# A change to a kernel

A Trainium2 kernel in Tile. Each change is traced through the code before it is run; then its result is given, and at the end why.

## The inputs

From the reference program:

~~~python
kernel_name = 'mk_decoder_preln_d1_seqx_r8_2adb53'
~~~

The reference program's inputs, by name, type and shape:

~~~text
x: float32 [32, 64, 512]
ctx_4096: float32 [32, 64, 512]
pos_BxS2: int32 [32, 64]
mask_BxSxS2_ik0: int32 [32, 64, 64]
L0_attn_in_proj_w: float32 [512, 2048]
L0_attn_conv_w: float32 [1024, 4]
L0_attn_conv_b: float32 [1024]
L0_attn_x_proj_w: float32 [64, 1024]
L0_attn_dt_proj_w: float32 [1024, 32]
L0_attn_dt_bias: float32 [1024]
L0_attn_A_log: float32 [1024, 16]
L0_attn_D_param: float32 [1024]
L0_attn_out_proj_w: float32 [512, 1024]
L0_attn_dt_ln_w: float32 [32]
L0_attn_B_ln_w: float32 [16]
L0_attn_C_ln_w: float32 [16]
L0_xattn_Wq: float32 [512, 4096]
L0_xattn_Wk: float32 [512, 1024]
L0_xattn_Wv: float32 [512, 1024]
L0_xattn_Wo: float32 [4096, 512]
L0_ffn_A_w: float32 [512, 512]
L0_ffn_B_w: float32 [512, 512]
L0_ffn_Wq_w: float32 [16, 512]
L0_ffn_keys: float32 [64, 16]
~~~

## The kernel

This version passes the check below. Parts that the changes do not touch are left out, as marked.

~~~python
import math
from contextlib import ExitStack
import concourse.bass as bass
import concourse.tile as tile
from concourse import mybir
from concourse.masks import make_identity
from concourse._compat import with_exitstack
F32 = mybir.dt.float32
F32R = mybir.dt.float32r
I32 = mybir.dt.int32
AF = mybir.ActivationFunctionType
ALU = mybir.AluOpType
AX = mybir.AxisListType
PSUM = bass.MemoryType.PSUM
DRAM = bass.MemoryType.DRAM
P = 128
NB = 32
S = 64
D = 512
T = NB * S
DIN = 1024
NST = 16
DTR = 32
KT = D // P
CH = DIN // P
HEADS = 32
KVH = 8
HD = 128
NEXP = 64
RANK = 8
LOGSET = "natural_log_exp_and_others"
GM = 256
NBM = GM // S
NTM = GM // P
NBLK = GM // 32
NE = 6
# ... lines 37 to 42 stand in the diff
NTA = GA // P
@with_exitstack
def decoder_kernel(
    ctx: ExitStack,
    tc: tile.TileContext,
    x,
    ctxT,
    pos,
    mask,
    w_in,
    conv_w,
    conv_b,
    w_x,
    w_dt,
    a_log,
    d_par,
    w_out,
    ln_w,
    w_q,
    w_k,
    w_v,
    w_o,
    f_a,
    f_b,
    f_r,
    f_k,
    rope_tab,
    out,
):
    nc = tc.nc
    PE, DVE, ACT, POOL, SP = nc.tensor, nc.vector, nc.scalar, nc.gpsimd, nc.sync
    dram = ctx.enter_context(tc.tile_pool(name="dram", bufs=1, space=DRAM))
    x1_d = dram.tile([T, D], F32, name="x1_d")
    const = ctx.enter_context(tc.tile_pool(name="const", bufs=1))
    ident = const.tile([P, P], F32, name="ident")
    make_identity(nc, ident)
    ACT.preload_act_table_set(LOGSET)
    def rsqrt_newton(pool, ms, n, tag):
        lg = pool.tile([P, n], F32, tag=tag + "_lg", name=tag + "_lg")
        ACT.activation(lg, ms, AF.Ln)
        r0 = pool.tile([P, n], F32, tag=tag + "_r0", name=tag + "_r0")
        ACT.activation(r0, lg, AF.Exp, scale=-0.5)
        t = pool.tile([P, n], F32, tag=tag + "_t", name=tag + "_t")
        DVE.tensor_tensor(t, r0, r0, ALU.mult)
        DVE.tensor_tensor(t, t, ms, ALU.mult)
        DVE.tensor_scalar(t, t, -0.5, 1.5, ALU.mult, ALU.add)
        r = pool.tile([P, n], F32, tag=tag + "_r", name=tag + "_r")
        DVE.tensor_tensor(r, r0, t, ALU.mult)
        return r
    def layernorm(pool, xts, tag):
        n = len(xts)
        mv = pool.tile([P, n, 2], F32, tag=tag + "_mv", name=tag + "_mv")
        for j, xt in enumerate(xts):
            st = pool.tile([P, 6], F32, tag=tag + "_st", name=tag + "_st")
            DVE.bn_stats(st, xt)
            DVE.bn_aggr(mv[:, j, :], st)
        var = pool.tile([P, n], F32, tag=tag + "_var", name=tag + "_var")
        DVE.tensor_scalar(var, mv[:, :, 1], 1e-5, None, ALU.add)
        rstd = rsqrt_newton(pool, var, n, tag)
        return mv, rstd
    def mamba():
        with ExitStack() as mctx:
            wp = mctx.enter_context(tc.tile_pool(name="m_w", bufs=1))
            p1 = mctx.enter_context(tc.tile_pool(name="m_p1", bufs=1))
            p2 = mctx.enter_context(tc.tile_pool(name="m_p2", bufs=2))
            ep = mctx.enter_context(tc.tile_pool(name="m_e", bufs=NE))
            ps_s = mctx.enter_context(tc.tile_pool(name="m_ps_s", bufs=2, space=PSUM))
            ps_m = mctx.enter_context(tc.tile_pool(name="m_ps_m", bufs=2, space=PSUM))
            ps_t = mctx.enter_context(tc.tile_pool(name="m_ps_t", bufs=2, space=PSUM))
            nw = DTR + 2 * NST
            wx = wp.tile([P, CH, nw], F32, name="wx")
            SP.dma_start(wx, w_x)
            wdt = wp.tile([DTR + 1, DIN], F32, name="wdt")
            SP.dma_start(wdt, w_dt)
            cw = wp.tile([P, CH, 4], F32, name="cw")
            SP.dma_start(cw, conv_w)
            cb = wp.tile([P, CH], F32, name="cb")
            SP.dma_start(cb, conv_b)
            dp = wp.tile([P, CH], F32, name="dp")
            SP.dma_start(dp, d_par)
            lnw = wp.tile([P, nw], F32, name="lnw")
            SP.dma_start(lnw, ln_w.unsqueeze(0).broadcast_to([P, nw]))
            alog = wp.tile([P, CH * NST], F32, name="alog")
            SP.dma_start(alog, a_log)
            a_neg = wp.tile([P, CH * NST], F32, name="a_neg")
            ACT.activation(a_neg, alog, AF.Exp)
            DVE.tensor_scalar(a_neg, a_neg, -1.0, -1e-25, ALU.mult, ALU.min)
            identr = wp.tile([P, P], F32R, name="identr")
            ACT.activation(identr, ident, AF.Copy)
            sel = wp.tile([P, 4, 4, 32], F32, name="sel")
            for q in range(4):
                for i in range(4):
                    POOL.tensor_scalar(
                        sel[:, q, i, :], ident[:, q * 32 : (q + 1) * 32], 1.0, None, ALU.mult
                    )
            delta = wp.tile([P, 32], F32, name="delta")
            DVE.tensor_tensor(delta, ident[:, 0:32], ident[:, 32:64], ALU.add)
            DVE.tensor_tensor(delta, delta, ident[:, 64:96], ALU.add)
            DVE.tensor_tensor(delta, delta, ident[:, 96:128], ALU.add)
            dtrT2 = []
            for i in range(2):
                t = wp.tile([DTR + 1, GM], F32, name=f"dtrT{i}")
                POOL.memset(t[DTR : DTR + 1, :], 1.0)
                dtrT2.append(t)
            class G:
                pass
            def front(g):
                v = G()
                v.g = g
                v.yt = []
                r0 = g * GM
                xts = []
                for j in range(NTM):
                    xt = p1.tile([P, D], F32, tag=f"xt{j}", name="xt", bufs=1)
                    SP.dma_start(xt, x[r0 + j * P : r0 + (j + 1) * P, :])
                    xts.append(xt)
                mv, rstd = layernorm(p2, xts, "mln")
                xnT = p2.tile([P, KT, GM], F32, tag="xnT", name="xnT", bufs=1)
                for j in range(NTM):
                    xn = p2.tile([P, D], F32, tag="ab", name="xn", bufs=1)
                    DVE.tensor_scalar(
                        xn, xts[j], mv[:, j, 0:1], rstd[:, j : j + 1], ALU.subtract, ALU.mult
                    )
                    pt = ps_t.tile([P, KT, P], F32, tag="pt", name="pt")
                    for k in range(KT):
                        PE.transpose(pt[:, k, :], xn[:, k * P : (k + 1) * P], ident)
                    ACT.activation(xnT[:, :, j * P : (j + 1) * P], pt, AF.Copy)
# ... lines 170 to 173 left out
                for c2 in range(CH):
                    pm = ps_m.tile([P, 2, NBM, S], F32, tag="pm", name="pm")
                    for h in range(2):
                        c = 2 * c2 + h
                        wi = p2.tile([P, KT, P], F32, tag="wi", name="wi", bufs=3)
                        SP.dma_start(wi, w_in[c])
                        for k in range(KT):
                            PE.matmul(
# ... lines 182 to 185 left out
                                stop=(k == KT - 1),
                            )
                    if c2 >= CH // 2:
                        ACT.activation(
                            xz[:, 2 * c2 : 2 * c2 + 2, :].rearrange("p h t -> p (h t)"),
                            pm.rearrange("p h b t -> p (h b t)"),
                            AF.Copy,
# ... lines 193 to 196 left out
                    for h in range(2):
                        c = 2 * c2 + h
                        acc = xz[:, c, :].rearrange("p (b t) -> p b t", t=S)
                        ACT.activation(
                            acc,
# ... lines 202 to 204 left out
                            scale=cw[:, c, 3:4],
                        )
                        for k in range(3):
                            sh = 3 - k
                            DVE.scalar_tensor_tensor(
                                acc[:, :, sh:],
                                pm[:, h, :, : S - sh],
                                cw[:, c, k : k + 1],
                                acc[:, :, sh:],
                                ALU.mult,
                                ALU.add,
# ... lines 216 to 220 left out
                pp = ps_t.tile([P, NTM, nw], F32, tag="pt", name="pp")
                for j in range(NTM):
                    for c in range(CH):
                        PE.matmul(
# ... lines 225 to 252 left out
                pd = ps_t.tile([DTR, NTM, P], F32, tag="pt", name="pd")
# ... lines 254 to 256 left out
                pc = ps_t.tile([NST, NTM, P], F32, tag="pt", name="pc")
# ... lines 258 to 266 left out
                for b in range(NBM // 2):
# ... lines 268 to 271 left out
                    v.crep.append(cr)
                pb = ps_t.tile([P, NTM, 4, NST], F32, tag="pt", name="pb")
                for j in range(NTM):
                    for q in range(4):
                        PE.matmul(
                            pb[:, j, q, :],
                            sel[:, q].rearrange("p a b -> p (a b)"),
                            ssm[:, j, DTR : DTR + NST],
# ... lines 280 to 282 left out
                bst = p2.tile([P, NBLK, NST], F32R, tag="bst", name="bst")
                pbv = pb.rearrange("p j q n -> p (j q) n")
                ACT.activation(bst, pbv, AF.Copy)
                DVE.tensor_tensor(
                    bst[64:128], pbv[64:128], bst[64:128].bitcast(F32), ALU.subtract
                )
                v.dgs = []
                for bk in range(NBLK):
                    dg = p2.tile([P, NST, 32], F32R, tag="dg", name="dg", bufs=12)
                    DVE.tensor_tensor(
                        dg,
                        bst[:, bk, :].bitcast(F32).unsqueeze(2).broadcast_to([P, NST, 32]),
                        delta.unsqueeze(1).broadcast_to([P, NST, 32]),
                        ALU.mult,
                    )
                    v.dgs.append(dg)
                yield v
            def prep(v, c2):
                pdt = ps_m.tile([P, 2, GM], F32, tag="pm", name="pdt")
                for h in range(2):
                    c = 2 * c2 + h
                    PE.matmul(
# ... lines 305 to 312 left out
                ACT.activation(ab, ab, AF.Exp, scale=-1.0)
                w1 = p2.tile([P, 2, GM], F32, tag="w1", name="w1", bufs=1)
                DVE.tensor_scalar(w1, ab, 1.0, None, ALU.add)
                lg = p2.tile([P, 2, GM], F32, tag="lg", name="lg", bufs=1)
                ACT.activation(lg, w1, AF.Ln)
                DVE.scalar_tensor_tensor(ab, w1, -1.0, ab, ALU.add, ALU.subtract)
                DVE.tensor_tensor(lg, lg, ab, ALU.subtract)
                dt = p2.tile([P, 2, GM], F32, tag="dt", name="dt")
                DVE.scalar_tensor_tensor(dt, pdt, 0.0, lg, ALU.max, ALU.add)
                dtx = p2.tile([P, 2, GM], F32, tag="w1", name="dtx", bufs=1)
                DVE.tensor_tensor(dtx, dt, v.xc[:, 2 * c2 : 2 * c2 + 2, :], ALU.mult)
                DVE.memset(dt.rearrange("p h (b t) -> p (h b) t", t=S)[:, :, 0:1], 1.0e28)
                hl = p2.tile([P, 2 * NBLK, 2, 2, 32], F32R, tag="hl", name="hl", bufs=1)
                dtxv = (
                    dtx.rearrange("p h (b t) -> p (h b) t", t=32)
                    .unsqueeze(2)
                    .broadcast_to([P, 2 * NBLK, 2, 32])
                )
                ACT.activation(hl[:, :, :, 0, :], dtxv, AF.Copy)
                DVE.tensor_tensor(
                    hl[:, :, :, 1, :], dtxv, hl[:, :, :, 0, :].bitcast(F32), ALU.subtract
                )
                sts = []
                for h in range(2):
                    st = p2.tile([P, NBLK, P], F32R, tag="st", name="st", bufs=NSTK)
                    for b4 in range(NBLK // 4):
                        pst = ps_t.tile([P, 4, P], F32R, tag="pt", name="pst")
                        for i in range(4):
                            src = hl[:, h * NBLK + b4 * 4 + i]
                            PE.transpose(
                                pst[:, i, :], src.rearrange("p a b t -> p (a b t)"), identr
                            )
                        ACT.activation(st[:, b4 * 4 : b4 * 4 + 4, :], pst.bitcast(F32), AF.Copy)
                    sts.append(st)
                return dt, sts
            def scan(v, c2, dt, sts):
                for h in range(2):
# ... lines 350 to 352 left out
                    for o in range(2):
                        e = ep.tile([P, NBM, 8, S], F32, tag="e", name="e")
                        for n in range(8):
                            ci = c * NST + o * 8 + n
                            ACT.activation(
                                e[:, :, n, :],
                                dt[:, h, :].rearrange("p (b t) -> p b t", t=S),
                                AF.Exp,
                                scale=a_neg[:, ci : ci + 1],
                            )
                        for b2 in range(NBM // 2):
                            pss = ps_s.tile([P, 2, 8, S], F32, tag="pss", name="pss")
                            for bb in range(2):
                                for u in range(2):
                                    bk = 4 * b2 + 2 * bb + u
                                    PE.matmul(
                                        pss[:, bb, :, u * 32 : u * 32 + 32],
# ... lines 370 to 375 left out
                            sc = DVE.tensor_tensor_scan(
# ... lines 377 to 380 left out
                                ALU.mult,
                                ALU.add,
                            )
                        for b2 in range(NBM // 2):
                            POOL.tensor_tensor(
# ... lines 386 to 388 left out
                                ALU.mult,
                            )
                        es.append(e)
# ... lines 392 to 394 left out
                    POOL.dma_start(
                        out=es[0].rearrange("p b n t -> p (b n t)"),
                        in_=es[1].rearrange("p b n t -> p (b n t)"),
                        accum_op=ALU.add,
                    )
                    def fin(v=v, c=c, e0=es[0]):
                        ys = p2.tile([P, NBM, S], F32, tag="ys", name="ys")
                        DVE.tensor_reduce(ys, e0.rearrange("p b n t -> p b t n"), AX.X, ALU.add)
                        ysf = ys.rearrange("p b t -> p (b t)")
                        DVE.scalar_tensor_tensor(
                            ysf, v.xc[:, c, :], dp[:, c : c + 1], ysf, ALU.mult, ALU.add
                        )
                        yt = p2.tile([P, GM], F32, tag="yt", name="yt", bufs=9)
                        DVE.tensor_tensor(yt, ysf, v.zs[:, c, :], ALU.mult)
                        v.yt.append(yt)
                        if c == CH - 1:
                            back(v.g, v)
                    pend.append(fin)
            def back(g, v):
                r0 = g * GM
                pos_ = [ps_m.tile([P, D], F32, tag="pm", name="po") for _ in range(NTM)]
                for c in range(CH):
                    wo = p2.tile([P, D], F32, tag="wo", name="wo", bufs=3)
                    SP.dma_start(wo, w_out[c])
                    for j in range(NTM):
                        PE.matmul(
                            pos_[j],
                            v.yt[c][:, j * P : (j + 1) * P],
                            wo,
# ... lines 424 to 426 left out
                for j in range(NTM):
                    xr = p2.tile([P, D], F32, tag="xr", name="xr", bufs=1)
                    SP.dma_start(xr, x[r0 + j * P : r0 + (j + 1) * P, :])
                    DVE.tensor_tensor(xr, pos_[j], xr, ALU.add)
                    SP.dma_start(x1_d[r0 + j * P : r0 + (j + 1) * P, :], xr)
            ng = T // GM
            npair = CH // 2
            pend = []
            vs = {}
            for v in front(0):
                vs[0] = v
            nxt = prep(vs[0], 0)
            gen = iter(())
            for k in range(ng * npair):
                g, c2 = divmod(k, npair)
                if c2 == 0 and g + 1 < ng:
                    gen = front(g + 1)
                cur = nxt
                if k + 1 < ng * npair:
                    g1, c1 = divmod(k + 1, npair)
                    if c1 == 0:
                        for vs[g1] in gen:
                            pass
                    nxt = prep(vs[g1], c1)
                scan(vs[g], c2, *cur)
                for _ in range(FP):
                    vs[g + 1] = next(gen, vs.get(g + 1))
            while pend:
                pend.pop(0)()
# ... lines 456 to 523 stand in the diff
                    cs = p2.tile([P, 2 * HD], F32, tag="cs", name="cs")
                    POOL.indirect_dma_start(
                        out=cs,
                        out_offset=None,
                        in_=rope_tab,
                        in_offset=bass.IndirectOffsetOnAxis(ap=pi[:, 0:1], axis=0),
                    )
# ... lines 531 to 701 stand in the diff
                    DVE.max(m1, sc)
                    s2 = p2.tile([P, NEXP], F32, tag="s2", name="s2")
                    DVE.match_replace(s2, m1, sc, -3.0e38)
                    m2 = p2.tile([P, 8], F32, tag="m2", name="m2")
                    DVE.max(m2, s2)
                    DVE.match_replace(s2, m2, s2, -3.0e38)
                    DVE.tensor_scalar(s2, s2, -3.0e38, None, ALU.is_equal)
                    DVE.tensor_scalar(sc, sc, m1[:, 0:1], None, ALU.subtract)
                    ACT.activation(sc, sc, AF.Exp)
                    DVE.tensor_tensor(sc, sc, s2, ALU.mult)
                    gs = p2.tile([P, 1], F32, tag="gs", name="gs")
                    DVE.tensor_reduce(gs, sc, AX.X, ALU.add)
                    DVE.reciprocal(gs, gs)
# ... lines 715 to 727 stand in the diff
                        pz.rearrange("p (e r) -> p e r", r=RANK),
                        sc.unsqueeze(2).broadcast_to([P, NEXP, RANK]),
                        ALU.mult,
                    )
                    pt = ps_t.tile([P, KT, P], F32, tag="pt", name="ptz")
# ... lines 733 to 746 stand in the diff
def _layout(np, i):
    def c(a):
        return np.ascontiguousarray(a)
    def slabs(w, n):
        k = w.shape[0] // P
        return c(w.reshape(k, P, -1, n).transpose(2, 1, 0, 3))
    def rows(w):
        return c(w.reshape(-1, P, w.shape[1]).transpose(1, 0, 2))
    def chan(v):
        return c(v.reshape(CH, P, -1).transpose(1, 0, 2).reshape(P, -1))
    a = {}
    a["x"] = c(i["x"].reshape(T, D))
    a["ctxT"] = c(i["ctx_4096"].reshape(T, D).T)
    a["pos"] = c(i["pos_BxS2"].reshape(T))
    a["mask"] = c(i["mask_BxSxS2_ik0"].transpose(1, 0, 2))
    a["w_in"] = slabs(i["L0_attn_in_proj_w"], P)
    a["conv_w"] = c(i["L0_attn_conv_w"].reshape(CH, P, 4).transpose(1, 0, 2))
    a["conv_b"] = chan(i["L0_attn_conv_b"])
    a["w_x"] = rows(i["L0_attn_x_proj_w"].T)
    a["w_dt"] = c(np.concatenate([i["L0_attn_dt_proj_w"].T, i["L0_attn_dt_bias"][None]], 0))
    a["a_log"] = chan(i["L0_attn_A_log"])
    a["d_par"] = chan(i["L0_attn_D_param"])
    a["w_out"] = c(i["L0_attn_out_proj_w"].T.reshape(CH, P, D))
    a["ln_w"] = np.concatenate(
        [i["L0_attn_dt_ln_w"], i["L0_attn_B_ln_w"], i["L0_attn_C_ln_w"]]
    )
    a["w_q"] = slabs(i["L0_xattn_Wq"], HD)
# ... lines 774 to 781 stand in the diff
        np.float32(1.0)
        / np.float32(10000.0) ** (np.arange(0, HD, 2, dtype=np.float32) / np.float32(HD))
# ... lines 784 to 790 stand in the diff
    import concourse.bacc as _bacc
    from concourse.bass_utils import run_bass_kernel_spmd as _run
    laid = _layout(_np, {k: _np.asarray(v) for k, v in inputs.items()})
    nc = _bacc.Bacc("TRN2", target_bir_lowering=False, num_devices=1)
    arrays, args = {}, []
    for name, a in laid.items():
        arrays[f"in_{name}"] = a
        args.append(
            nc.dram_tensor(
                f"in_{name}", a.shape, mybir.dt.from_np(a.dtype), kind="ExternalInput"
            ).ap()
        )
    args.append(nc.dram_tensor("out_0", (T, D), F32, kind="ExternalOutput").ap())
    with tile.TileContext(nc) as tc:
        decoder_kernel(tc, *args)
    r = _run(nc, [arrays], core_ids=[0])
    return r.results[0]["out_0"].reshape(_OUT_SHAPE)
~~~

## The check

Each version is built for the chip and then run in the instruction-level simulator with its race detector on. The run must end, and the outputs must be finite and agree with the reference within bounds. A version can fail by a data race, a semaphore race, a deadlock, NaN or inf, wrong values, a read of memory that it has not written, or a refusal by the build. The simulator fills memory that was never written with NaN and refuses most reads of bytes that still belong to an earlier tile. Tile gives a tile its slot at its first write; tiles of one tag take their slots in the order in which the code first writes them, while other ready work may be reordered; a deadlock over slots is found when the kernel is built. The race detector takes semaphore waits and drains, with what follows from them, as order. Queue order serves between TensorE's matmuls and transposes, except in the row-tile case below; on another engine it does not order a compute instruction's write after an earlier compute instruction's read, whatever the distance. It also counts as data races, when nothing orders them, two engines on one PSUM bank and 32-partition quadrant, reads included; two matmuls from different row tiles of one tiling mode into one bank and quadrant; and two Pool instructions in which different Q7 cores both read or both write the same 16 partitions, the cores being counted from each operand's start partition. A wait on an engine's compute instruction covers its earlier compute instructions. Most reads of SBUF or PSUM bytes last written under another tensor's name are refused, padding included.

## Change 1, to the kernel above

~~~diff
--- before.py
+++ after.py
@@ -37,6 +37,7 @@
 LAG = 1
 LAG_O = 1
 NSTK = 3
+NWO = 7
 FP = 2
 GA = 512
 NBA = GA // S
@@ -456,68 +457,80 @@
     def attention():
         with ExitStack() as actx:
             wp = actx.enter_context(tc.tile_pool(name="a_w", bufs=1))
-            p1 = actx.enter_context(tc.tile_pool(name="a_p1", bufs=1))
             p2 = actx.enter_context(tc.tile_pool(name="a_p2", bufs=2))
-            p3 = actx.enter_context(tc.tile_pool(name="a_p3", bufs=3))
             ps_q = actx.enter_context(tc.tile_pool(name="a_ps_q", bufs=2, space=PSUM))
             ps_s = actx.enter_context(tc.tile_pool(name="a_ps_s", bufs=2, space=PSUM))
             ps_t = actx.enter_context(tc.tile_pool(name="a_ps_t", bufs=1, space=PSUM))
             ps_v = actx.enter_context(tc.tile_pool(name="a_ps_v", bufs=2, space=PSUM))
             ps_o = actx.enter_context(tc.tile_pool(name="a_ps_o", bufs=1, space=PSUM))
-            fa = wp.tile([P, KT, D], F32, name="fa")
-            SP.dma_start(fa, f_a)
-            fb = wp.tile([P, KT, D], F32, name="fb")
-            SP.dma_start(fb, f_b)
-            fr = wp.tile([P, KT, NST], F32, name="fr")
-            SP.dma_start(fr, f_r)
             fk = wp.tile([NST, NEXP], F32, name="fk")
             SP.dma_start(fk, f_k)
             neg = wp.tile([P, 1], F32, name="neg")
             DVE.memset(neg, -1e9 * math.sqrt(HD))
             SCALE = 1.0 / math.sqrt(HD)
-            def split(pool, src, shape, tag, bufs, lo_engine, psum_src=False):
-                hi = pool.tile(shape, F32R, tag=tag + "h", name=tag + "h", bufs=bufs)
-                lo = pool.tile(shape, F32R, tag=tag + "l", name=tag + "l", bufs=bufs)
+            def split(src, shape, tag, bufs, lo_engine):
+                hi = p2.tile(shape, F32R, tag=tag + "h", name=tag + "h", bufs=bufs)
+                lo = p2.tile(shape, F32R, tag=tag + "l", name=tag + "l", bufs=bufs)
                 ACT.activation(hi, src, AF.Copy)
                 lo_engine.tensor_tensor(lo, src, hi.bitcast(F32), ALU.subtract)
                 return hi, lo
             def load_split(src, shape, tag, bufs):
-                stg = p2.tile(shape, F32, tag="stg", name="stg", bufs=4)
+                stg = p2.tile(shape, F32, tag="stg", name="stg", bufs=3)
                 SP.dma_start(stg, src)
-                return split(p2, stg, shape, tag, bufs, POOL)
-            for g in range(T // GA):
-                r0 = g * GA
-                b0 = g * NBA
-                accs = []
-                for j in range(NTA):
-                    a = p1.tile([P, D], F32, tag=f"acc{j}", name="acc")
-                    SP.dma_start(a, x1_d[r0 + j * P : r0 + (j + 1) * P, :])
-                    accs.append(a)
-                mv, rstd = layernorm(p2, accs, "aln")
-                xh = p1.tile([P, KT, GA], F32R, tag="xh", name="xh")
-                xl = p1.tile([P, KT, GA], F32R, tag="xl", name="xl")
-                ch = p1.tile([P, KT, GA], F32R, tag="ch", name="ch")
-                cl = p1.tile([P, KT, GA], F32R, tag="cl", name="cl")
+                return split(stg, shape, tag, bufs, POOL)
+            frs = wp.tile([P, KT, NST], F32, name="frs")
+            SP.dma_start(frs, f_r)
+            frh = wp.tile([P, KT, NST], F32R, name="frh")
+            frl = wp.tile([P, KT, NST], F32R, name="frl")
+            ACT.activation(frh, frs, AF.Copy)
+            DVE.tensor_tensor(frl, frs, frh.bitcast(F32), ALU.subtract)
+            def mm3(o, lh, ll, rh, rl, first, last):
+                PE.matmul(o, lh, rh, start=first, stop=False)
+                PE.matmul(o, lh, rl, start=False, stop=False)
+                PE.matmul(o, ll, rh, start=False, stop=last)
+            class G:
+                pass
+            def normed_T(v, tag):
+                mv, rstd = layernorm(p2, v.accs, tag)
+                hi = p2.tile([P, KT, GA], F32R, tag="xh", name="xh", bufs=2)
+                lo = p2.tile([P, KT, GA], F32R, tag="xl", name="xl", bufs=2)
                 for j in range(NTA):
                     xn = p2.tile([P, D], F32, tag="t1", name="xn", bufs=2)
                     DVE.tensor_scalar(
-                        xn, accs[j], mv[:, j, 0:1], rstd[:, j : j + 1], ALU.subtract, ALU.mult
+                        xn, v.accs[j], mv[:, j, 0:1], rstd[:, j : j + 1], ALU.subtract, ALU.mult
                     )
                     pt = ps_t.tile([P, KT, P], F32, tag="pt", name="pt")
                     for k in range(KT):
                         PE.transpose(pt[:, k, :], xn[:, k * P : (k + 1) * P], ident)
                     js = slice(j * P, (j + 1) * P)
-                    ACT.activation(xh[:, :, js], pt, AF.Copy)
-                    DVE.tensor_tensor(xl[:, :, js], pt, xh[:, :, js].bitcast(F32), ALU.subtract)
-                    stg = p2.tile([P, KT, P], F32, tag="stg", name="stgc", bufs=4)
+                    ACT.activation(hi[:, :, js], pt, AF.Copy)
+                    DVE.tensor_tensor(lo[:, :, js], pt, hi[:, :, js].bitcast(F32), ALU.subtract)
+                return hi, lo
+            def prelim(g):
+                v = G()
+                v.g = g
+                r0 = g * GA
+                b0 = g * NBA
+                v.accs = []
+                for j in range(NTA):
+                    a = p2.tile([P, D], F32, tag=f"acc{j}", name="acc", bufs=2)
+                    SP.dma_start(a, x1_d[r0 + j * P : r0 + (j + 1) * P, :])
+                    v.accs.append(a)
+                v.ch = p2.tile([P, KT, GA], F32R, tag="ch", name="ch", bufs=1)
+                v.cl = p2.tile([P, KT, GA], F32R, tag="cl", name="cl", bufs=1)
+                for j in range(NTA):
+                    js = slice(j * P, (j + 1) * P)
+                    stg = p2.tile([P, KT, P], F32, tag="stg", name="stgc", bufs=3)
                     SP.dma_start(
                         stg,
                         ctxT[:, r0 + j * P : r0 + (j + 1) * P].rearrange("(k p) t -> p k t", p=P),
                     )
-                    ACT.activation(ch[:, :, js], stg, AF.Copy)
-                    POOL.tensor_tensor(cl[:, :, js], stg, ch[:, :, js].bitcast(F32), ALU.subtract)
-                cosT = p1.tile([P, GA], F32, tag="cosT", name="cosT")
-                sinT = p1.tile([P, GA], F32, tag="sinT", name="sinT")
+                    ACT.activation(v.ch[:, :, js], stg, AF.Copy)
+                    POOL.tensor_tensor(
+                        v.cl[:, :, js], stg, v.ch[:, :, js].bitcast(F32), ALU.subtract
+                    )
+                v.cosT = p2.tile([P, GA], F32, tag="cosT", name="cosT", bufs=2)
+                v.sinT = p2.tile([P, GA], F32, tag="sinT", name="sinT", bufs=2)
                 for j in range(NTA):
                     pi = p2.tile([P, 1], I32, tag="pi", name="pi")
                     SP.dma_start(pi, pos[r0 + j * P : r0 + (j + 1) * P].unsqueeze(1))
@@ -531,171 +544,178 @@
                     pt = ps_t.tile([P, KT, P], F32, tag="pt", name="pcs")
                     for i in range(2):
                         PE.transpose(pt[:, i, :], cs[:, i * HD : (i + 1) * HD], ident)
-                    ACT.activation(cosT[:, j * P : (j + 1) * P], pt[:, 0, :], AF.Copy)
-                    ACT.activation(sinT[:, j * P : (j + 1) * P], pt[:, 1, :], AF.Copy)
-                mk = p1.tile([P, NBA, S], I32, tag="mk", name="mk")
+                    ACT.activation(v.cosT[:, j * P : (j + 1) * P], pt[:, 0, :], AF.Copy)
+                    ACT.activation(v.sinT[:, j * P : (j + 1) * P], pt[:, 1, :], AF.Copy)
+                mk = p2.tile([P, NBA, S], I32, tag="mk", name="mk", bufs=1)
                 for h in range(2):
                     SP.dma_start(mk[64 * h : 64 * h + 64], mask[:, b0 : b0 + NBA, :])
-                mz = p1.tile([P, NBA, S], I32, tag="mz", name="mz")
-                DVE.tensor_scalar(mz, mk, 0, None, ALU.is_equal)
-                def mm3(o, lh, ll, rh, rl, first, last):
-                    PE.matmul(o, lh, rh, start=first, stop=False)
-                    PE.matmul(o, lh, rl, start=False, stop=False)
-                    PE.matmul(o, ll, rh, start=False, stop=last)
-                def rope(pq, outs):
-                    t1 = p2.tile([P, GA], F32, tag="t1", name="t1", bufs=2)
-                    DVE.tensor_tensor(t1, pq, cosT, ALU.mult)
-                    qs = p2.tile([P, GA], F32, tag="qs", name="qs", bufs=2)
-                    ACT.activation(qs[0:64], pq[64:128], AF.Copy)
-                    ACT.activation(qs[64:128], pq[0:64], AF.Copy)
-                    POOL.tensor_tensor(qs, qs, sinT, ALU.mult)
-                    n = GA // len(outs)
-                    for i, o in enumerate(outs):
-                        POOL.tensor_tensor(
-                            o,
-                            t1[:, i * n : (i + 1) * n].rearrange("p (b t) -> p b t", t=S),
-                            qs[:, i * n : (i + 1) * n].rearrange("p (b t) -> p b t", t=S),
-                            ALU.add,
+                v.mz = p2.tile([P, NBA, S], I32, tag="mz", name="mz", bufs=2)
+                DVE.tensor_scalar(v.mz, mk, 0, None, ALU.is_equal)
+                v.xh, v.xl = normed_T(v, "aln")
+                return v
+            def rope(v, pq, o):
+                t1 = p2.tile([P, GA], F32, tag="t1", name="t1", bufs=2)
+                DVE.tensor_tensor(t1, pq, v.cosT, ALU.mult)
+                t2 = p2.tile([P, GA], F32, tag="t2", name="t2", bufs=2)
+                DVE.tensor_tensor(t2[0:64], pq[64:128], v.sinT[64:128], ALU.mult)
+                DVE.tensor_tensor(t2[64:128], pq[0:64], v.sinT[0:64], ALU.mult)
+                POOL.tensor_tensor(
+                    o,
+                    t1.rearrange("p (b t) -> p b t", t=S),
+                    t2.rearrange("p (b t) -> p b t", t=S),
+                    ALU.add,
+                )
+            def proj(v, kv):
+                w = G()
+                if kv % 2 == 0:
+                    wv = [
+                        load_split(w_v[kv // 2, :, 2 * i : 2 * i + 2, :], [P, 2, 2 * HD], f"wv{i}", 1)
+                        for i in range(2)
+                    ]
+                    v.vt = p2.tile([P, NTA, 2 * HD], F32, tag="vt", name="vt")
+                    for j2 in range(NTA // 2):
+                        pv = ps_q.tile([P, 2, 2 * HD], F32, tag="pq", name="pv")
+                        for jj in range(2):
+                            js = slice((2 * j2 + jj) * P, (2 * j2 + jj + 1) * P)
+                            for k in range(KT):
+                                wh, wl = wv[k // 2]
+                                mm3(
+                                    pv[:, jj, :],
+                                    v.ch[:, k, js],
+                                    v.cl[:, k, js],
+                                    wh[:, k % 2, :],
+                                    wl[:, k % 2, :],
+                                    k == 0,
+                                    k == KT - 1,
+                                )
+                        ACT.activation(v.vt[:, 2 * j2 : 2 * j2 + 2, :], pv, AF.Copy)
+                w.vt = v.vt
+                w.vo = (kv % 2) * HD
+                kh, kl = load_split(w_k[kv], [P, KT, HD], "wq", 4)
+                pk = ps_q.tile([P, GA], F32, tag="pq", name="pk")
+                for k in range(KT):
+                    mm3(
+                        pk, kh[:, k, :], kl[:, k, :], v.ch[:, k, :], v.cl[:, k, :], k == 0, k == KT - 1
+                    )
+                w.kT = p2.tile([P, NBA, S], F32, tag="kT", name="kT")
+                rope(v, pk, w.kT)
+                w.qT = p2.tile([P, NBA, 4, S], F32, tag="qT", name="qT", bufs=2)
+                for h in range(4):
+                    qh, ql = load_split(w_q[kv * 4 + h], [P, KT, HD], "wq", 4)
+                    pq = ps_q.tile([P, GA], F32, tag="pq", name="pq")
+                    for k in range(KT):
+                        mm3(
+                            pq,
+                            qh[:, k, :],
+                            ql[:, k, :],
+                            v.xh[:, k, :],
+                            v.xl[:, k, :],
+                            k == 0,
+                            k == KT - 1,
                         )
-                vt = None
-                for kv in range(KVH):
-                    if kv % 2 == 0:
-                        vh, vl = load_split(w_v[kv // 2, :, 0:2, :], [P, 2, 2 * HD], "wv0", 1)
-                        vh2, vl2 = load_split(w_v[kv // 2, :, 2:4, :], [P, 2, 2 * HD], "wv1", 1)
-                        vt = p2.tile([P, NTA, 2 * HD], F32, tag="vt", name="vt")
-                        for j2 in range(NTA // 2):
-                            pv = ps_q.tile([P, 2, 2 * HD], F32, tag="pq", name="pv")
-                            for jj in range(2):
-                                js = slice((2 * j2 + jj) * P, (2 * j2 + jj + 1) * P)
-                                for k in range(KT):
-                                    wh, wl = (vh, vl) if k < 2 else (vh2, vl2)
-                                    mm3(
-                                        pv[:, jj, :],
-                                        ch[:, k, js],
-                                        cl[:, k, js],
-                                        wh[:, k % 2, :],
-                                        wl[:, k % 2, :],
-                                        k == 0,
-                                        k == KT - 1,
-                                    )
-                            ACT.activation(vt[:, 2 * j2 : 2 * j2 + 2, :], pv, AF.Copy)
-                    vo = (kv % 2) * HD
-                    kh, kl = load_split(w_k[kv], [P, KT, HD], "wq", 4)
-                    pk = ps_q.tile([P, GA], F32, tag="pq", name="pk")
-                    for k in range(KT):
-                        mm3(pk, kh[:, k, :], kl[:, k, :], ch[:, k, :], cl[:, k, :], k == 0, k == KT - 1)
-                    kT = p2.tile([P, NBA, S], F32, tag="kT", name="kT")
-                    rope(pk, [kT])
-                    qTs = [
-                        p2.tile([P, 4, 4, S], F32, tag="qT", name="qT", bufs=4)
-                        for _ in range(NBA // 4)
-                    ]
-                    wos = []
-                    for h in range(4):
-                        qh, ql = load_split(w_q[kv * 4 + h], [P, KT, HD], "wq", 4)
-                        pq = ps_q.tile([P, GA], F32, tag="pq", name="pq")
-                        for k in range(KT):
-                            mm3(pq, qh[:, k, :], ql[:, k, :], xh[:, k, :], xl[:, k, :], k == 0, k == KT - 1)
-                        rope(pq, [q[:, :, h, :] for q in qTs])
-                    for h in range(4):
-                        wos.append(load_split(w_o[kv * 4 + h], [P, D], "wo", 8))
-                    for u in range(NBA // 4):
-                        qT = qTs[u]
-                        pS = ps_s.tile([P, 2, 4, S], F32, tag="pS", name="pS")
+                    rope(v, pq, w.qT[:, :, h, :])
+                w.wos = [load_split(w_o[kv * 4 + h], [P, D], "wo", NWO) for h in range(4)]
+                return w
+            def attn(v, w):
+                for u in range(NBA // 4):
+                    pS = ps_s.tile([P, 2, 4, S], F32, tag="pS", name="pS")
+                    for pr in range(2):
+                        for b in range(4):
+                            PE.matmul(
+                                pS[:, pr, b, :],
+                                w.qT[:, u * 4 + b, 2 * pr : 2 * pr + 2, :].rearrange(
+                                    "p h t -> p (h t)"
+                                ),
+                                w.kT[:, u * 4 + b, :],
+                                start=True,
+                                stop=True,
+                            )
+                    DVE.copy_predicated(
+                        pS,
+                        v.mz[:, u * 4 : u * 4 + 4, :].unsqueeze(1).broadcast_to([P, 2, 4, S]),
+                        neg.unsqueeze(2).unsqueeze(3).broadcast_to([P, 2, 4, S]),
+                    )
+                    pS8 = pS.rearrange("p a b t -> p (a b) t")
+                    mx = p2.tile([P, 8], F32, tag="mx", name="mx")
+                    DVE.tensor_reduce(mx, pS8, AX.X, ALU.max)
+                    e = p2.tile([P, 8, S], F32, tag="e", name="e", bufs=2)
+                    DVE.tensor_tensor(
+                        e, pS8, mx.unsqueeze(2).broadcast_to([P, 8, S]), ALU.subtract
+                    )
+                    ACT.activation(e, e, AF.Exp, scale=SCALE)
+                    sm = p2.tile([P, 8], F32, tag="sm", name="sm")
+                    DVE.tensor_reduce(sm, e, AX.X, ALU.add)
+                    DVE.reciprocal(sm, sm)
+                    en = p2.tile([P, 2, 4, S], F32, tag="en", name="en", bufs=2)
+                    POOL.tensor_tensor(
+                        en.rearrange("p a b t -> p (a b) t"),
+                        e,
+                        sm.unsqueeze(2).broadcast_to([P, 8, S]),
+                        ALU.mult,
+                    )
+                    pT = ps_t.tile([P, 2, 2, P], F32, tag="pt", name="pT")
+                    for bp in range(2):
                         for pr in range(2):
-                            for b in range(4):
-                                PE.matmul(
-                                    pS[:, pr, b, :],
-                                    qT[:, b, 2 * pr : 2 * pr + 2, :].rearrange("p h t -> p (h t)"),
-                                    kT[:, u * 4 + b, :],
-                                    start=True,
-                                    stop=True,
-                                )
-                        DVE.copy_predicated(
-                            pS,
-                            mz[:, u * 4 : u * 4 + 4, :].unsqueeze(1).broadcast_to([P, 2, 4, S]),
-                            neg.unsqueeze(2).unsqueeze(3).broadcast_to([P, 2, 4, S]),
-                        )
-                        pS8 = pS.rearrange("p a b t -> p (a b) t")
-                        mx = p2.tile([P, 8], F32, tag="mx", name="mx")
-                        DVE.tensor_reduce(mx, pS8, AX.X, ALU.max)
-                        e = p2.tile([P, 8, S], F32, tag="e", name="e", bufs=2)
-                        DVE.tensor_tensor(
-                            e, pS8, mx.unsqueeze(2).broadcast_to([P, 8, S]), ALU.subtract
-                        )
-                        ACT.activation(e, e, AF.Exp, scale=SCALE)
-                        sm = p2.tile([P, 8], F32, tag="sm", name="sm")
-                        DVE.tensor_reduce(sm, e, AX.X, ALU.add)
-                        DVE.reciprocal(sm, sm)
-                        en = p2.tile([P, 2, 4, S], F32, tag="en", name="en", bufs=2)
-                        POOL.tensor_tensor(
-                            en.rearrange("p a b t -> p (a b) t"),
-                            e,
-                            sm.unsqueeze(2).broadcast_to([P, 8, S]),
-                            ALU.mult,
-                        )
-                        pT = ps_t.tile([P, 2, 2, P], F32, tag="pt", name="pT")
+                            PE.transpose(
+                                pT[:, bp, pr, :],
+                                en[:, pr, 2 * bp : 2 * bp + 2, :].rearrange("p b t -> p (b t)"),
+                                ident,
+                            )
+                    aT = p2.tile([P, 2, 2 * P], F32, tag="aT", name="aT", bufs=2)
+                    ACT.activation(aT, pT.rearrange("p a b t -> p a (b t)"), AF.Copy)
+                    xTh = p2.tile([P, 4, 4 * S], F32R, tag="xTh", name="xTh", bufs=2)
+                    xTl = p2.tile([P, 4, 4 * S], F32R, tag="xTl", name="xTl", bufs=2)
+                    for bb in range(2):
+                        pv = ps_v.tile([P, 2, 4, S], F32, tag="pv", name="pav")
                         for bp in range(2):
-                            for pr in range(2):
-                                PE.transpose(
-                                    pT[:, bp, pr, :],
-                                    en[:, pr, 2 * bp : 2 * bp + 2, :].rearrange("p b t -> p (b t)"),
-                                    ident,
-                                )
-                        aT = p2.tile([P, 2, 2 * P], F32, tag="aT", name="aT", bufs=2)
-                        ACT.activation(aT, pT.rearrange("p a b t -> p a (b t)"), AF.Copy)
-                        xTh = p2.tile([P, 4, 4 * S], F32R, tag="xTh", name="xTh", bufs=2)
-                        xTl = p2.tile([P, 4, 4 * S], F32R, tag="xTl", name="xTl", bufs=2)
-                        for bb in range(2):
-                            pv = ps_v.tile([P, 2, 4, S], F32, tag="pv", name="pav")
-                            for bp in range(2):
-                                PE.matmul(
-                                    pv[:, bp].rearrange("p h t -> p (h t)"),
-                                    vt[64 * bb : 64 * bb + 64, u * 2 + bp, vo : vo + HD],
-                                    aT[64 * bb : 64 * bb + 64, bp, :],
-                                    start=True,
-                                    stop=True,
-                                )
-                            hv = xTh.rearrange("p h (c b t) -> p b c h t", b=2, t=S)[:, bb]
-                            lv = xTl.rearrange("p h (c b t) -> p b c h t", b=2, t=S)[:, bb]
-                            ACT.activation(hv, pv, AF.Copy)
-                            DVE.tensor_tensor(lv, pv, hv.bitcast(F32), ALU.subtract)
-                        for jj in range(2):
-                            js = slice(jj * P, (jj + 1) * P)
-                            po = ps_o.tile([P, D], F32, tag="po", name="po")
-                            for h in range(4):
-                                mm3(
-                                    po,
-                                    xTh[:, h, js],
-                                    xTl[:, h, js],
-                                    wos[h][0],
-                                    wos[h][1],
-                                    h == 0,
-                                    h == 3,
-                                )
-                            a = accs[2 * u + jj]
-                            DVE.tensor_tensor(a, po, a, ALU.add)
-                mv, rstd = layernorm(p2, accs, "fln")
-                x3T = p1.tile([P, KT, GA], F32, tag="x3T", name="x3T")
-                for j in range(NTA):
-                    xn = p2.tile([P, D], F32, tag="t1", name="xn3", bufs=2)
-                    DVE.tensor_scalar(
-                        xn, accs[j], mv[:, j, 0:1], rstd[:, j : j + 1], ALU.subtract, ALU.mult
-                    )
-                    pt = ps_t.tile([P, KT, P], F32, tag="pt", name="pt3")
-                    for k in range(KT):
-                        PE.transpose(pt[:, k, :], xn[:, k * P : (k + 1) * P], ident)
-                    ACT.activation(x3T[:, :, j * P : (j + 1) * P], pt, AF.Copy)
+                            PE.matmul(
+                                pv[:, bp].rearrange("p h t -> p (h t)"),
+                                w.vt[64 * bb : 64 * bb + 64, u * 2 + bp, w.vo : w.vo + HD],
+                                aT[64 * bb : 64 * bb + 64, bp, :],
+                                start=True,
+                                stop=True,
+                            )
+                        hv = xTh.rearrange("p h (c b t) -> p b c h t", b=2, t=S)[:, bb]
+                        lv = xTl.rearrange("p h (c b t) -> p b c h t", b=2, t=S)[:, bb]
+                        ACT.activation(hv, pv, AF.Copy)
+                        DVE.tensor_tensor(lv, pv, hv.bitcast(F32), ALU.subtract)
+                    for jj in range(2):
+                        js = slice(jj * P, (jj + 1) * P)
+                        po = ps_o.tile([P, D], F32, tag="po", name="po")
+                        for h in range(4):
+                            mm3(
+                                po,
+                                xTh[:, h, js],
+                                xTl[:, h, js],
+                                w.wos[h][0],
+                                w.wos[h][1],
+                                h == 0,
+                                h == 3,
+                            )
+                        a = v.accs[2 * u + jj]
+                        DVE.tensor_tensor(a, po, a, ALU.add)
+            def ffn(v):
+                r0 = v.g * GA
+                xh, xl = normed_T(v, "fln")
+                fas = [load_split(f_a[k], [P, D], "wo", NWO) for k in range(KT)]
                 pr_ = ps_q.tile([P, GA], F32, tag="pq", name="prq")
                 for k in range(KT):
-                    PE.matmul(
-                        pr_[0:NST, :], fr[:, k, :], x3T[:, k, :], start=(k == 0), stop=(k == KT - 1)
-                    )
-                rq = p2.tile([NST, GA], F32, tag="qs", name="rq", bufs=2)
+                    mm3(
+                        pr_[0:NST, :],
+                        frh[:, k, :],
+                        frl[:, k, :],
+                        xh[:, k, :],
+                        xl[:, k, :],
+                        k == 0,
+                        k == KT - 1,
+                    )
+                rq = p2.tile([NST, GA], F32, tag="t2", name="rq", bufs=2)
                 ACT.activation(rq, pr_[0:NST, :], AF.Copy)
+                fbs = None
                 for j in range(NTA):
+                    js = slice(j * P, (j + 1) * P)
                     psc = ps_s.tile([P, NEXP], F32, tag="pS", name="psc")
-                    PE.matmul(psc, rq[:, j * P : (j + 1) * P], fk, start=True, stop=True)
+                    PE.matmul(psc, rq[:, js], fk, start=True, stop=True)
                     sc = p2.tile([P, NEXP], F32, tag="sc", name="sc")
                     ACT.activation(sc, psc, AF.Copy)
                     m1 = p2.tile([P, 8], F32, tag="m1", name="m1")
@@ -715,13 +735,9 @@
                     DVE.tensor_scalar(sc, sc, gs, None, ALU.mult)
                     pz = ps_v.tile([P, D], F32, tag="pv", name="pz")
                     for k in range(KT):
-                        PE.matmul(
-                            pz,
-                            x3T[:, k, j * P : (j + 1) * P],
-                            fa[:, k, :],
-                            start=(k == 0),
-                            stop=(k == KT - 1),
-                        )
+                        mm3(pz, xh[:, k, js], xl[:, k, js], fas[k][0], fas[k][1], k == 0, k == KT - 1)
+                    if fbs is None:
+                        fbs = [load_split(f_b[k], [P, D], "wq", 4) for k in range(KT)]
                     zg = p2.tile([P, NEXP, RANK], F32, tag="t1", name="zg", bufs=2)
                     DVE.tensor_tensor(
                         zg,
@@ -733,14 +749,29 @@
                     zf = zg.rearrange("p e r -> p (e r)")
                     for k in range(KT):
                         PE.transpose(pt[:, k, :], zf[:, k * P : (k + 1) * P], ident)
-                    zT = p2.tile([P, KT, P], F32, tag="en", name="zT", bufs=2)
-                    ACT.activation(zT, pt, AF.Copy)
+                    zh = p2.tile([P, KT, P], F32R, tag="en", name="zh", bufs=2)
+                    zl = p2.tile([P, KT, P], F32R, tag="e", name="zl", bufs=2)
+                    ACT.activation(zh, pt, AF.Copy)
+                    DVE.tensor_tensor(zl, pt, zh.bitcast(F32), ALU.subtract)
                     po = ps_o.tile([P, D], F32, tag="po", name="pfo")
                     for k in range(KT):
-                        PE.matmul(po, zT[:, k, :], fb[:, k, :], start=(k == 0), stop=(k == KT - 1))
-                    ot = p2.tile([P, D], F32, tag="qs", name="ot", bufs=2)
-                    DVE.scalar_tensor_tensor(ot, po, 2.0, accs[j], ALU.mult, ALU.add)
-                    SP.dma_start(out[r0 + j * P : r0 + (j + 1) * P, :], ot)
+                        mm3(po, zh[:, k, :], zl[:, k, :], fbs[k][0], fbs[k][1], k == 0, k == KT - 1)
+                    DVE.scalar_tensor_tensor(v.accs[j], po, 2.0, v.accs[j], ALU.mult, ALU.add)
+                    SP.dma_start(out[r0 + j * P : r0 + (j + 1) * P, :], v.accs[j])
+            n = (T // GA) * KVH
+            vs = {0: prelim(0)}
+            nxt = proj(vs[0], 0)
+            for i in range(n):
+                cur = nxt
+                if i + 1 < n:
+                    g1, k1 = divmod(i + 1, KVH)
+                    if k1 == 0:
+                        vs[g1] = prelim(g1)
+                    nxt = proj(vs[g1], k1)
+                g, kv = divmod(i, KVH)
+                attn(vs[g], cur)
+                if kv == KVH - 1:
+                    ffn(vs[g])
     mamba()
     attention()
 _OUT_SHAPE = (NB, S, D)
@@ -774,8 +805,8 @@
     a["w_k"] = slabs(i["L0_xattn_Wk"], HD)
     a["w_v"] = slabs(i["L0_xattn_Wv"], 2 * HD)
     a["w_o"] = c(i["L0_xattn_Wo"].reshape(HEADS, HD, D))
-    a["f_a"] = rows(i["L0_ffn_A_w"].T)
-    a["f_b"] = rows(i["L0_ffn_B_w"].T)
+    a["f_a"] = c(i["L0_ffn_A_w"].T.reshape(KT, P, D))
+    a["f_b"] = c(i["L0_ffn_B_w"].T.reshape(KT, P, D))
     a["f_r"] = rows(i["L0_ffn_Wq_w"].T)
     a["f_k"] = c(i["L0_ffn_keys"].T)
     inv = (
@@ -784,7 +815,7 @@
     ).astype(np.float32)
     fr = (np.arange(512, dtype=np.float32)[:, None] * inv[None, :]).astype(np.float32)
     cs, sn = np.cos(fr).astype(np.float32), np.sin(fr).astype(np.float32)
-    a["rope_tab"] = c(np.concatenate([cs, cs, -sn, sn], 1))
+    a["rope_tab"] = c(np.concatenate([cs, cs, sn, -sn], 1))
     return a
 def kernel(**inputs):
     import numpy as _np
~~~

### Trace

1. Hunks in order.
- `NWO = 7` is new.
- Pools `a_p1` and `a_p3` go, and so do resident `fa`, `fb`. `fr` becomes the split pair `frh`, `frl`.
- `split` and `load_split` write to `p2`, with `stg` at 3 buffers.
- `normed_T` fills `xh`/`xl` (bufs 2). `prelim(g)` loads acc, ch/cl, cosT/sinT, mk/mz.
- `rope` swaps halves by two DVE multiplies from PSUM into `t2`, and `qT` becomes one tile per kv.
- `proj(v, kv)` makes vt, kT, qT and four `wo` pairs. `attn(v, w)` consumes them.
- `ffn` takes `f_a` through tag `wo`, `f_b` through tag `wq`, and all its large products through `mm3`. The output is written from `v.accs[j]`.
- The driver issues `proj(i+1)` before `attn(i)`, and `ffn` after every eighth `attn`.
- Layout: `f_a`, `f_b` become [KT, P, D], and the table's sine signs are swapped.

2. Is the rotation still right? The table now gives `sn` on rows 0..63 of sinT and `-sn` on 64..127. `t2[0:64] = pq[64:128] * sinT[64:128]` gives -sn times the upper half. `t2[64:128] = pq[0:64] * sinT[0:64]` gives +sn times the lower half. The former code gave the same: sinT[0:64] was -sn, against the moved upper half. Each DVE instruction has one PSUM input and one SBUF input, so the rules on two PSUM inputs and on two SBUF quadrants are not touched.

3. Layout of the FFN weights: `rows` gave [P, k, D] with row k*128+p. `reshape(KT, P, D)[k]` gives [P, D] with the same rows. `load_split(f_a[k], [P, D], ...)` matches its shape. `f_r` still uses `rows`, and `frs` is [P, KT, NST]. These agree.

4. PSUM: pools q 2, s 2, t 1, v 2, o 1 make 8 banks. Each tile is at most 512 fp32 per partition, thus one bank. In `pv`, the two jj groups share a bank but run one after the other on disjoint columns. The second group's start clears bits only, and the first group is finished by then.

5. SBUF must be added, since it is close. Bytes per partition in `p2`: stg 3*2048 = 6144; xh, xl 32768; t1 4096; acc 16384; ch, cl 16384; cosT, sinT 8192; cs 2048; mk 2048; mz 4096; t2 4096; wv 8192; vt 8192; wq 16384; kT 4096; qT 16384; wo 2*7*2048 = 28672; e, en 8192; aT 4096; xTh, xTl 16384; sc, s2 1024. The sum is 207872. Adding ident 512, `a_w` about 1056, and small tiles padded to 32 bytes about 1280 gives about 210720. The Trainium skill's SBUF page leaves about 208 KiB = 212992. It fits with roughly 2.2 KiB left. An eighth wo pair would add 4096.

6. The tag `wo` has seven slots for `woh` and seven for `wol`. Who holds them in the steady state? At i = 0, `nxt = proj(vs[0], 0)` has filled four. `proj(1)` then writes three more, and its fourth needs a slot of wos(0). That slot comes free when `attn(0)` finishes. Does anything in `attn(0)` sit behind the fourth write? attn uses pS, mx, e, sm, en, pt, aT, xTh, xTl, pv, po, none of which is first written after that wo inside proj. The stuck ACT copy can be overtaken by ready work, and the held `stg` is not read by attn. So attn(0) runs, releases its four, and proj(1) completes. The same holds for a middle trip such as i = 4.

7. Group boundary, i = 7. Here `k1 == 0`, so `prelim(1)` runs, then `proj(vs[1], 0)`, to be called proj(8), then `attn(7)`, then `ffn(vs[0])`.
- acc: two slots, groups 0 and 1. Enough.
- ch/cl: one slot. Group 0's last reader is proj(7), already before it in the code. Enough.
- xh/xl: prelim(0), prelim(1) and ffn(0) are the first three writers. The third takes the slot of group 0, last read by proj(7). Enough.
- qT, kT, vt: two each, holding 7 and 8. Enough.
- wo: proj(8) writes four. These are read only by `w.wos[h][0]`, `w.wos[h][1]` in attn(8), which stands in trip i = 8, after ffn(0).

8. Inside ffn(0), `fas = [load_split(f_a[k], [P, D], "wo", NWO) for k in range(KT)]` asks for four more. After attn(7) has released wos(7), the live ones are wos(8)[0..3], then fas[0], fas[1], fas[2]: seven. fas[3] needs an eighth. Which of the seven can come free first?
- fas[0..2] are read in `mm3(pz, ..., fas[k][0], fas[k][1], ...)` for every j from 0 to 3. None is released before the j = 3 product. The j = 0 product already has k = 3 and reads fas[3]. So these wait on fas[3] itself.
- wos(8)[h] are released after attn(8)'s `po` products, for u = 1, jj = 1.

9. Can attn(8) be scheduled ahead of ffn(0) to free wos(8)? Its output tile has tag `po` in `ps_o`, one bank. `pfo` in ffn(0) has the same tag and is earlier in code order, so `po` of attn(8) is first written after `pfo` of j = 0..3. `pfo` for j = 0 needs zh, which needs `pt`/ptz, which needs zg, which reads `pz`, which needs fas[3]. So fas[3] waits for wos(8), wos(8) for attn(8)'s po, that po for pfo, and pfo for fas[3]. The circle closes. Reordering of ready work does not open it, because every link is a wait for a held slot, data or first-write order within a tag.

10. Could fas be written before wos(8), or wos(8) be later? First writes of one tag follow code order, and proj(8) stands before ffn(0). wos(8) hold their slots in any schedule. The final ffn(3) has no following proj and would need only four, but ffn(0) is met first.

11. Remaining places. `fbs` uses tag wq with 4 slots. proj(8)'s wq pairs are transient, read only by its own products, so the four come free. zh in tag `en` and zl in tag `e` are 2048 bytes with two slots each, fine. `DVE.scalar_tensor_tensor(v.accs[j], po, 2.0, v.accs[j], ...)` works in place at equal indices, and the DMA out reads afterwards under a tracked dependency. `mm3` operands are F32R on both sides.

12. Weighing: space, banks, layout and signs hold. The `wo` tag needs 4 + 4 = 8 slots across ffn(0) against `NWO = 7`, with no release possible in between, on every schedule. The forecast is that the build finds a slot deadlock at fas[3] in ffn of group 0, before any value is computed.

Verdict before the run: it deadlocks (chance of passing: 4 in 100).

### Result

The version deadlocked.

~~~text
DeadlockException: Deadlock detected!
Tile acc_13034 (needed by I-13035, InstDMACopy from kernel.py::517) is waiting for a slot of tag 'acc0' of pool 'a_p2' (bufs=2); all of that tag's slots are held by acc_7450, acc_9996.
Tile acc_13036 (needed by I-13037, InstDMACopy from kernel.py::517) is waiting for a slot of tag 'acc1' of pool 'a_p2' (bufs=2); all of that tag's slots are held by acc_7452, acc_9998.
Tile acc_13038 (needed by I-13039, InstDMACopy from kernel.py::517) is waiting for a slot of tag 'acc2' of pool 'a_p2' (bufs=2); all of that tag's slots are held by acc_10000, acc_7454.
Tile acc_13040 (needed by I-13041, InstDMACopy from kernel.py::517) is waiting for a slot of tag 'acc3' of pool 'a_p2' (bufs=2); all of that tag's slots are held by acc_10002, acc_7456.
Tile cs_13086 (needed by I-13089, InstDMACopy from kernel.py::538) is waiting for a slot of tag 'cs' (without tag= or offset=, a tile's tag is its name) of pool 'a_p2' (bufs=2); all of that tag's slots are held by cs_13064, cs_13075.
Tile pi_16100 (needed by I-16101, InstDMACopy from kernel.py::536) is waiting for a slot of tag 'pi' (without tag= or offset=, a tile's tag is its name) of pool 'a_p2' (bufs=2); all of that tag's slots are held by pi_13084, pi_13095.
Tile mz_16147 (needed by I-16148, InstTensorScalarPtr from kernel.py::553) is waiting for a slot of tag 'mz' (without tag= or offset=, a tile's tag is its name) of pool 'a_p2' (bufs=2); all of that tag's slots are held by mz_10071, mz_13109.
Tile woh_10569 (needed by I-10571, InstActivation from kernel.py::474) is waiting for a slot of tag 'woh' (without tag= or offset=, a tile's tag is its name) of pool 'a_p2' (bufs=7); all of that tag's slots are held by woh_10330, woh_10336, woh_10342, woh_10348, woh_10551, woh_10557, woh_10563.
[cut]
~~~

## Trying a fix

Steps 8 to 10 found this. The four held tiles woh_10330 to woh_10348 are wos(8), woh_10551 to woh_10563 are fas[0..2], and woh_10569 is fas[3]. A repair must keep wos(8) behind ffn(0); by step 5, an eighth pair would not fit.

~~~diff
--- before.py
+++ after.py
@@ -615,7 +615,8 @@
                         )
                     rope(v, pq, w.qT[:, :, h, :])
-                w.wos = [load_split(w_o[kv * 4 + h], [P, D], "wo", NWO) for h in range(4)]
+                w.kv = kv
                 return w
             def attn(v, w):
+                w.wos = [load_split(w_o[w.kv * 4 + h], [P, D], "wo", NWO) for h in range(4)]
                 for u in range(NBA // 4):
                     pS = ps_s.tile([P, 2, 4, S], F32, tag="pS", name="pS")
~~~

With the load at the head of attn, every reader of an earlier tile of tag wo stands before the next set's first writes, so seven slots suffice for each set of four. The stg order changes too: the wo loads follow proj(i+1), which waits only on earlier work. Space stays at about 210720 bytes. The remaining risk is a race that the deadlock hid; it looks unlikely. Chance of passing: 86 in 100.

The patched version passed the check.

The pass confirms that slot order was the fault and that 7 pairs and the SBUF total suffice; the patched version was not run on a chip. The patch cures the cycle. It gives up the early place of the `w_o` loads in `proj`, while the rest of `proj(i+1)` stays ahead of `attn(i)`. "A repair must keep wos(8) behind ffn(0)" is too strong: by the code, building `fas` anew inside the loop over `j` would also open the circle, since the pair of `fas[0]` would come free after its one product and `fas[3]` could take it. That was not run.

## Why change 1 failed

The rule that decides is that tiles of one tag are first written in code order; it comes from the check's statement. Before the change two things protected these lines: `wos` was filled and read within one trip of the kv loop, and the FFN read `fa` from its own resident tile in `a_w`. Tag "wo" thus had no user in the tail and no set held across it.

On a chip. The build stops while the instructions are being ordered, so no program exists and nothing reaches a chip.

The trace in hindsight. Steps 8 to 10 decided it. The message bears out the seven holders and the waiting `fas[3]`; the link through `po` rests on the code, as the printed part of the message does not name that tag. Step 5's list adds up to 207872 bytes. The result settles that the build gets as far as ordering instructions. The patched version keeps `NWO = 7`, the early call of `proj`, the table and the weight layout, so its pass in the simulator also bears out steps 2, 3, 4 and 5. Step 6 describes "wo" loads issued inside `proj`, which the patch moves, so the pass does not test it; the first message does bear it out, since the holders are already wos(8) and fas[0..2], so the sets of the earlier trips had been released.

To carry over. When a software pipeline issues the next group's loads before the current group's tail, and the tail borrows a tag those loads use, add the slots already held to the slots the tail needs at once, and check whether the holders' release waits on the tail, through data or through first-write order in any tag, here the one-slot `po`.
